# A change to a kernel

A Trainium2 kernel in raw Bass for eight cores. Each change is traced through the code before it is run; then its result is given, and at the end why.

## The inputs

The reference program's inputs, by name, type and shape, before any split over the cores:

~~~text
x: float32 [4, 128, 64, 160]
L0_conv_w1: float32 [128, 128]
L0_conv_b1: float32 [128]
L0_conv_g1: float32 [128]
L0_conv_be1: float32 [128]
L0_conv_m1: float32 [128]
L0_conv_v1: float32 [128]
L0_conv_off_w: float32 [27, 256, 3, 3]
L0_conv_off_b: float32 [27]
L0_conv_dcn_w: float32 [128, 128, 3, 3]
L0_conv_dcn_b: float32 [128]
L0_conv_g2: float32 [128]
L0_conv_be2: float32 [128]
L0_conv_m2: float32 [128]
L0_conv_v2: float32 [128]
L1_conv_kernel_td: float32 [128, 1, 9, 128]
L1_conv_kernel_dt: float32 [128, 1, 9, 128]
L1_conv_kernel_lr: float32 [128, 1, 9, 128]
L1_conv_kernel_rl: float32 [128, 1, 9, 128]
~~~

## The kernel

This version passes the check below.

~~~python
from contextlib import ExitStack
import numpy as np
import concourse.bass as bass
from concourse import mybir
F32 = mybir.dt.float32
I32 = mybir.dt.int32
U32 = mybir.dt.uint32
ALU = mybir.AluOpType
ACT = mybir.ActivationFunctionType
B, C, H, W = 4, 128, 64, 160
P = 128
CORES = 8
CORE_OF_IMAGE = (0, 2, 4, 6)
WP = W + 2
PADDED = (H + 2) * WP + 2
TAPS = 9
CORNERS = 4
PATCH = CORNERS * C
TABLE_W = W + 2
TABLE_ROWS = (H + 2) * TABLE_W
TR, TC = 4, 32
BLOCKS, JT = H // TR, W // TC
TILES = BLOCKS * JT
OFFS = 3 * TAPS
KX = 3
STRIDE = 32
SLOTS = 4
GROUP_TAPS = 3
PAIRED_TAPS = 6
FLIPS = 3
FLIP_ROWS = TR + 2
SP = 4
SW = W + 2 * SP
COL = H + 2 * SP
V_STEPS, H_STEPS = H - 1, W - 1
CUT_FIRST, CUT_STEPS = 100, 11
EPS = 1e-5
STATS = H // 2
N_CONST = 2 * P + JT * 2 * TAPS + OFFS
assert TR * TC == P and C == P and JT * TAPS <= P
def shape_constants():
    c = np.zeros((P, N_CONST), np.float32)
    c[:, 0:P] = np.eye(P, dtype=np.float32)
    c[:, P:2 * P] = np.kron(np.eye(C // 4), np.full((4, 4), 0.25))
    p, tap = np.arange(P), np.arange(TAPS)
    at = np.zeros((P, JT, 2, TAPS), np.float32)
    at[:, :, 0, :] = (p // TC)[:, None, None] + (tap // 3 - 1)
    at[:, :, 1, :] = (p % TC)[:, None, None] + (np.arange(JT) * TC)[None, :, None] + (tap % 3 - 1)
    c[:, 2 * P:N_CONST - OFFS] = at.reshape(P, -1)
    for kx in range(KX):
        c[kx * STRIDE:kx * STRIDE + OFFS, N_CONST - OFFS:] = np.eye(OFFS, dtype=np.float32)
    return c
def feat_units(b):
    return range(0, 3) if b == 0 else range(2 * b + 1, min(2 * b + 3, H // 2))
def first_fill(b):
    return sum(len(feat_units(k)) + 2 for k in range(b))
def build(nc, x, xflip, table, consts, params, w1t, offw, offb, dcnw, sweepw, out):
    with ExitStack() as ctx:
        def sb(name, shape, dt=F32):
            return ctx.enter_context(nc.sbuf_tensor(name, shape, dt))
        def sem(name):
            return ctx.enter_context(nc.semaphore(name))
        cst = sb("cst", [P, N_CONST])
        ident, avg4 = cst[:, 0:P], cst[:, P:2 * P]
        pixel_yx = cst[:, 2 * P:N_CONST - OFFS].rearrange("p (j n) -> p j n", j=JT)
        sum_kx = cst[0:KX * STRIDE, N_CONST - OFFS:]
        prm = sb("prm", [P, 10])
        w1_sb = sb("w1_sb", [P, C])
        w1r = sb("w1r", [P, C])
        offw_sb = sb("offw_sb", [P, 6, KX * STRIDE])
        offb_sb = sb("offb_sb", [P, OFFS])
        dcn_sb = sb("dcn_sb", [P, TAPS, C])
        mean_w = sb("mean_w", [P, JT, C])
        bn = sb("bn", [P, 8])
        inv1, inv2, c1, c2 = (bn[:, k:k + 1] for k in (2, 3, 4, 5))
        c1n = sb("c1n", [P, 1])
        ones = sb("ones", [P, P])
        inv2_diag = sb("inv2_diag", [P, P])
        stat = sb("stat", [P, STATS, 6])
        mv = sb("mv", [P, 2])
        dev = sb("dev", [P, 4])
        norm = sb("norm", [P, 2, 2])
        img = sb("img", [P, H, W])
        flip = sb("flip", [P, FLIPS, FLIP_ROWS * WP])
        featx = sb("featx", [P, PADDED])
        out_cols = featx[:, 0:W * H].rearrange("p (w h) -> p w h", h=H)
        ysb = sb("ysb", [P, JT, TR, TC])
        base = sb("base", [P, JT, OFFS])
        off = sb("off", [P, JT, OFFS])
        fl_i = sb("fl_i", [P, JT, 2 * TAPS], I32)
        gt = sb("gt", [P, JT, 2 * TAPS])
        fl = sb("fl", [P, JT, 2 * TAPS])
        frac = sb("frac", [P, JT, 2 * TAPS])
        row_no = sb("row_no", [P, JT, TAPS])
        mask = sb("mask", [P, JT, TAPS])
        wa = sb("wa", [P, JT, TAPS])
        wb = sb("wb", [P, JT, TAPS])
        low = sb("low", [P, JT, 2 * TAPS])
        idx = sb("idx", [P, 2, JT, TAPS], U32)
        wts = sb("wts", [P, 2, JT, TAPS, CORNERS])
        inside = sb("inside", [P, P])
        inside_t = sb("inside_t", [P, 2, P])
        corners = sb("corners", [P, SLOTS, TAPS, PATCH])
        all_corners = corners[:].rearrange("p s k n -> p (s k n)")
        sweep_w = all_corners[:, 0:TAPS * PATCH].rearrange("p (s k o) -> p s k o", s=4, o=C)
        state = all_corners[:, TAPS * PATCH:TAPS * PATCH + H * SW].rearrange("p (h w) -> p h w", w=SW)
        samp = sb("samp", [P, 3, GROUP_TAPS * P])
        dcn_mean = samp[:].rearrange("p u n -> p (u n)")[:, 0:JT * P].rearrange("p (j n) -> p j n", j=JT)
        pre = sb("pre", [P, 2, TR, TC])
        col = sb("col", [P, 2, COL])
        def bank(name):
            return ctx.enter_context(nc.psum_tensor(name, [P, 512], F32))
        turned = [bank(f"turned{u}") for u in range(3)]
        pacc = [bank(f"pacc{u}") for u in range(2)]
        pconv = [bank(f"pconv{u}") for u in range(2)]
        poff = bank("poff")
        psmall, pinside = pacc[1], poff[:, 2 * P:3 * P]
        const_in = sem("const_in")
        w1_in = sem("w1_in")
        offw_in = sem("offw_in")
        dcn_in = sem("dcn_in")
        sweep_w_in = [sem(f"sweep_w_in{s}") for s in range(4)]
        x_in = [sem(f"x_in{b}") for b in range(BLOCKS)]
        flip_in = [sem(f"flip_in{b}") for b in range(BLOCKS)]
        zeroed = sem("zeroed")
        bn_step = sem("bn_step")
        bn_root = sem("bn_root")
        stats_done = sem("stats_done")
        gn_step = sem("gn_step")
        avg_mm = sem("avg_mm")
        gn_root = sem("gn_root")
        norm_ready = sem("norm_ready")
        w1_scaled = sem("w1_scaled")
        c1_mm = sem("c1_mm")
        c1_ready = sem("c1_ready")
        dcn_scaled = sem("dcn_scaled")
        mean_mm = sem("mean_mm")
        mean_kept = sem("mean_kept")
        mean_turned = sem("mean_turned")
        mean_ready = sem("mean_ready")
        flip_ready = sem("flip_ready")
        conv_mm = sem("conv_mm")
        conv_kept = sem("conv_kept")
        off_mm = sem("off_mm")
        calc = sem("calc")
        off_ready = sem("off_ready")
        mask_ready = sem("mask_ready")
        idx_ready = sem("idx_ready")
        wts_ready = sem("wts_ready")
        inside_ready = sem("inside_ready")
        inside_mm = sem("inside_mm")
        inside_kept = sem("inside_kept")
        fetched = [[sem(f"fetched{s}_{u}") for u in range(3)] for s in range(SLOTS)]
        scaled = sem("scaled")
        blended = sem("blended")
        turn_mm = sem("turn_mm")
        samp_ready = sem("samp_ready")
        acc_mm = sem("acc_mm")
        acc_done = sem("acc_done")
        pre_ready = sem("pre_ready")
        inv2_ready = sem("inv2_ready")
        mid_ready = sem("mid_ready")
        pads_zero = sem("pads_zero")
        state_norm = sem("state_norm")
        row_mm = sem("row_mm")
        row_ready = sem("row_ready")
        col_mm = sem("col_mm")
        col_ready = sem("col_ready")
        col_kept = sem("col_kept")
        out_ready = sem("out_ready")
        out_saved = sem("out_saved")
        LEVELS = CORNERS - 1
        def tile_at(t):
            return divmod(t, JT)
        def pixels(image, t):
            b, j = tile_at(t)
            return image[:, b * TR:(b + 1) * TR, j * TC:(j + 1) * TC]
        def padded_rows(a, r0, r1):
            return a[:, r0 * WP:r1 * WP].rearrange("p (r w) -> p r w", w=WP)[:, :, 1:1 + W]
        def feat_bank(b, n):
            return turned[n] if b == 0 else pconv[n % 2]
        cuts = [*range(W, 16, -16), 16, 4, 0]
        stores = [(lo, hi) for hi, lo in zip(cuts, cuts[1:])]
        def row_of(sweep, t):
            return t + 1 if sweep == 0 else H - 2 - t
        def row_part(n, part):
            cut = CUT_FIRST - SP * (n % CUT_STEPS)
            return (0, cut) if part == 0 else (cut, W)
        def parts_needed(n, part):
            return 2 * n if part or n % CUT_STEPS == 0 else 2 * n - 1
        def col_of(sweep, t):
            return t + 1 if sweep == 2 else W - 2 - t
        norm_rows = [(0, 2), (2, 4), *((r, r + 4) for r in range(4, H, 4))]
        norm_waits = {1: 1, 2: 2, 4: 3, 8: len(norm_rows)}
        block = ctx.enter_context(nc.Block())
        @block.sync
        def _(sp):
            for b in range(BLOCKS):
                sp.dma_start(img[:, b * TR:(b + 1) * TR, :], x[:, b * TR:(b + 1) * TR, :]).then_inc(x_in[b], 16)
                if b == 0:
                    sp.dma_start(cst[:], consts).then_inc(const_in, 16)
                    sp.dma_start(prm[:], params).then_inc(const_in, 16)
                    sp.dma_start(offb_sb[:], offb.partition_broadcast(P)).then_inc(const_in, 16)
            sp.dma_start(w1_sb[:], w1t).then_inc(w1_in, 16)
            for b in range(BLOCKS):
                if b >= FLIPS:
                    sp.wait_ge(conv_mm, first_fill(b - FLIPS + 1))
                sp.dma_start(flip[:, b % FLIPS, :], xflip[:, b * TR * WP:(b * TR + FLIP_ROWS) * WP]).then_inc(flip_in[b], 16)
                if b == 0:
                    sp.dma_start(offw_sb[:], offw).then_inc(offw_in, 16)
                if b == 1:
                    sp.dma_start(dcn_sb[:], dcnw).then_inc(dcn_in, 16)
            sp.wait_ge(turn_mm, TILES - SLOTS + 1)
            for s in range(4):
                sp.dma_start(sweep_w[:, s], sweepw[:, s]).then_inc(sweep_w_in[s], 16)
            for n, (lo, hi) in enumerate(stores):
                sp.wait_ge(out_ready, W - lo)
                sp.dma_start(out[:, lo:hi, :], out_cols[:, lo:hi, :]).then_inc(out_saved, 16)
            sp.wait_ge(out_saved, 16 * len(stores))
        @block.gpsimd
        def _(pool):
            pool.memset(featx[:], 0.0).then_inc(zeroed, 1)
            for t in range(TILES):
                b, j = tile_at(t)
                s = t % SLOTS
                if j == 0:
                    pool.wait_ge(idx_ready, b + 1)
                if t >= SLOTS:
                    pool.wait_ge(turn_mm, t - SLOTS + 1)
                for k in range(TAPS):
                    u = k // GROUP_TAPS
                    pool.indirect_dma_start(
                        out=corners[:, s, k, :], out_offset=None, in_=table,
                        in_offset=bass.IndirectOffsetOnAxis(ap=idx[:, b % 2, j, k:k + 1], axis=0)).then_inc(fetched[s][u], 16)
            pool.wait_ge(turn_mm, TILES)
            pool.memset(state[:, :, 0:SP], 0.0).then_inc(pads_zero, 1)
            pool.memset(state[:, :, SP + W:SW], 0.0).then_inc(pads_zero, 1)
            pool.wait_ge(mid_ready, TILES)
            for n in range(W):
                w = W - 1 - n
                pool.wait_ge(col_ready, H_STEPS + 1 + n)
                pool.tensor_tensor(out_cols[:, w, :], img[:, :, w], col[:, (H_STEPS + n) % 2, SP:SP + H], ALU.add).then_inc(out_ready, 1)
        @block.tensor
        def _(pe):
            def group_average(n):
                for k in range(2):
                    pe.wait_ge(gn_step, 5 * n + 1 + 2 * k)
                    src = mv[:, 0:1] if k == 0 else dev[:, 1:2]
                    pe.matmul(psmall[:, k:k + 1], avg4, src, start=True, stop=True).then_inc(avg_mm, 1)
            def feats(b):
                n = first_fill(b)
                for i, unit in enumerate(feat_units(b)):
                    if b:
                        pe.wait_ge(conv_kept, n + i - 1)
                    pe.matmul(feat_bank(b, n + i)[:, 0:2 * W], w1r[:], img[:, 2 * unit:2 * unit + 2, :].rearrange("p r w -> p (r w)"),
                              start=True, stop=True).then_inc(conv_mm, 1)
            def offset_half(b, i, sources=(0, 1)):
                n = first_fill(b) + len(feat_units(b)) + i
                if 0 in sources:
                    pe.wait_ge(flip_ready, b + 1)
                if 1 in sources:
                    pe.wait_ge(conv_kept, n - i)
                for k in range(6):
                    if k // 3 in sources:
                        at = (2 * i + k % 3) * WP
                        if k < 3:
                            rows = flip[:, b % FLIPS, at:at + 2 * WP]
                        else:
                            rows = featx[:, b * TR * WP + at:b * TR * WP + at + 2 * WP]
                        mm = pe.matmul(pconv[n % 2][0:KX * STRIDE, 0:2 * WP], offw_sb[:, k, :], rows,
                                       start=(k == 0), stop=(k == 5))
                if 1 in sources:
                    mm.then_inc(conv_mm, 1)
            def keep_clock_up(n):
                for _ in range(n):
                    pe.matmul(poff[:, 0:2 * P], ident, cst[:, 0:2 * P], start=True, stop=True)
            def offsets(b):
                pe.wait_ge(conv_kept, first_fill(b + 1))
                if b:
                    pe.wait_ge(inside_kept, b)
                for j in range(JT):
                    mm = pe.matmul(poff[:, j * OFFS:(j + 1) * OFFS], ysb[0:KX * STRIDE, j].rearrange("p r c -> p (r c)"),
                                   sum_kx, start=True, stop=True)
                mm.then_inc(off_mm, 1)
            def turn_inside(b):
                pe.wait_ge(inside_ready, b + 1)
                pe.transpose(pinside, inside[:], ident).then_inc(inside_mm, 1)
            def turn(t):
                pe.wait_ge(blended, LEVELS * (t + 1))
                if t:
                    pe.wait_ge(samp_ready, t)
                else:
                    pe.wait_ge(mean_ready, 2)
                for k in range(TAPS):
                    u, i = divmod(k, GROUP_TAPS)
                    mm = pe.transpose(turned[u][:, i * P:(i + 1) * P], corners[:, t % SLOTS, k, 0:C], ident)
                mm.then_inc(turn_mm, 1)
            def product(t):
                b, j = tile_at(t)
                acc = pacc[t % 2][:, 0:P]
                if t >= 2:
                    pe.wait_ge(pre_ready, t - 1)
                if j == 0:
                    pe.wait_ge(inside_kept, b + 1)
                pe.matmul(acc, mean_w[:, j, :], inside_t[:, b % 2, :], start=True, stop=False)
                pe.matmul(acc, ident, padded_rows(featx, b * TR + 1, b * TR + 1 + TR)[:, :, j * TC:(j + 1) * TC],
                          start=False, stop=False)
                pe.wait_ge(samp_ready, t + 1)
                for k in range(TAPS):
                    u, i = divmod(k, GROUP_TAPS)
                    mm = pe.matmul(acc, dcn_sb[:, k, :], samp[:, u, i * P:(i + 1) * P], start=False, stop=(k == TAPS - 1))
                mm.then_inc(acc_mm, 1)
            pe.wait_ge(const_in, 48)
            pe.wait_ge(x_in[BLOCKS - 8], 16)
            keep_clock_up(10)
            group_average(0)
            pe.wait_ge(norm_ready, 1)
            pe.wait_ge(w1_in, 16)
            pe.matmul(psmall[:, 2:3], w1_sb[:], norm[:, 0, 1:2], start=True, stop=True).then_inc(c1_mm, 1)
            pe.wait_ge(w1_scaled, 1)
            feats(0)
            pe.wait_ge(offw_in, 16)
            for source in range(2):
                for i in range(2):
                    offset_half(0, i, (source,))
            offsets(0)
            pe.wait_ge(inv2_ready, 1)
            pe.matmul(psmall[:, P:2 * P], ones[:], inv2_diag[:], start=True, stop=True)
            pe.wait_ge(dcn_in, 16)
            for k in range(TAPS):
                mm = pe.matmul(psmall[:, 4 + k:5 + k], dcn_sb[:, k, :], norm[:, 0, 1:2], start=True, stop=True)
            mm.then_inc(mean_mm, 1)
            pe.wait_ge(mean_kept, 1 + JT)
            for j in range(JT):
                mm = pe.transpose(turned[j // 4][:, (j % 4) * P:(j % 4 + 1) * P], dcn_mean[:, j, :], ident)
            mm.then_inc(mean_turned, 1)
            turn_inside(0)
            feats(1)
            offset_half(1, 0)
            offset_half(1, 1)
            pe.wait_ge(dcn_scaled, 1)
            for t in range(TILES + 1):
                b, j = tile_at(t)
                if t >= 1:
                    product(t - 1)
                if b + 1 < BLOCKS and b and j == 0:
                    offset_half(b + 1, 1)
                if t < TILES:
                    turn(t)
                if b + 1 < BLOCKS:
                    if j == 0:
                        offsets(b + 1)
                    if j == 2:
                        turn_inside(b + 1)
                if b + 2 < BLOCKS:
                    if j == JT - 2:
                        feats(b + 2)
                    if j == JT - 1:
                        offset_half(b + 2, 0)
            keep_clock_up(4)
            group_average(1)
            keep_clock_up(2)
            pe.wait_ge(pads_zero, 2)
            pe.wait_ge(state_norm, 1)
            for sweep in range(2):
                pe.wait_ge(sweep_w_in[sweep], 16)
                for t in range(V_STEPS):
                    n = sweep * V_STEPS + t
                    prev = row_of(sweep, t - 1)
                    for part in range(2):
                        lo, hi = row_part(n, part)
                        if n:
                            pe.wait_ge(row_ready, parts_needed(n, part))
                        for k in range(TAPS):
                            for half in (slice(0, C // 2), slice(C // 2, C)):
                                mm = pe.matmul(turned[part][half, 0:hi - lo], sweep_w[:, sweep, k, half],
                                               state[:, prev, lo + k:hi + k], start=(k == 0), stop=(k == TAPS - 1))
                        mm.then_inc(row_mm, 1)
            for sweep in range(2, 4):
                pe.wait_ge(sweep_w_in[sweep], 16)
                for t in range(H_STEPS):
                    n = (sweep - 2) * H_STEPS + t
                    pe.wait_ge(col_ready, n + 1)
                    for k in range(TAPS):
                        for half in (slice(0, C // 2), slice(C // 2, C)):
                            mm = pe.matmul(turned[n % 2][half, 0:H], sweep_w[:, sweep, k, half], col[:, n % 2, k:k + H],
                                           start=(k == 0), stop=(k == TAPS - 1))
                    mm.then_inc(col_mm, 1)
                    pe.matmul(pacc[0][0:C // 2, 0:P], ident[:, 0:C // 2], ident, start=True, stop=True)
        @block.scalar
        def _(act):
            def root(n):
                act.wait_ge(gn_step, 5 * n + 4)
                act.activation(dev[:, 3:4], dev[:, 2:3], ACT.Sqrt).then_inc(gn_root, 1)
            def normalize_flip(b):
                rows = padded_rows(flip[:, b % FLIPS], 1 if b == 0 else 0, FLIP_ROWS - (1 if b == BLOCKS - 1 else 0))
                act.wait_ge(flip_in[b], 16)
                act.activation(rows, rows, ACT.Identity, bias=norm[:, 0, 1:2], scale=norm[:, 0, 0:1]).then_inc(flip_ready, 1)
            def keep_feats(b):
                n = first_fill(b)
                for i, unit in enumerate(feat_units(b)):
                    act.wait_ge(conv_mm, n + i + 1)
                    act.activation(padded_rows(featx, 2 * unit + 1, 2 * unit + 3),
                                   feat_bank(b, n + i)[:, 0:2 * W].rearrange("p (r w) -> p r w", w=W),
                                   ACT.Identity, bias=c1n[:], scale=inv1).then_inc(conv_kept, 1)
            def keep_half(b, i):
                n = first_fill(b) + len(feat_units(b)) + i
                if b:
                    act.wait_ge(off_mm, b)
                act.wait_ge(conv_mm, n + 1)
                for kx in range(KX):
                    part = slice(kx * STRIDE, (kx + 1) * STRIDE)
                    rows = pconv[n % 2][part, 0:2 * WP].rearrange("p (r w) -> p r w", w=WP)[:, :, kx:kx + W]
                    op = act.copy(ysb[part, :, 2 * i:2 * i + 2, :].rearrange("p j r c -> p r j c"),
                                  rows.rearrange("p r (j c) -> p r j c", c=TC))
                op.then_inc(conv_kept, 1)
            def masks(b):
                act.wait_ge(off_ready, b + 1)
                if b:
                    act.wait_ge(inside_ready, b)
                act.activation(mask[:], off[:, :, 2 * TAPS:OFFS], ACT.Sigmoid).then_inc(mask_ready, 1)
            def keep_inside(b):
                act.wait_ge(inside_mm, b + 1)
                act.copy(inside_t[:, b % 2, :], pinside).then_inc(inside_kept, 1)
            def scale_corner(t, u):
                b, j = tile_at(t)
                s = t % SLOTS
                if j == 0 and u == 0:
                    act.wait_ge(wts_ready, b + 1)
                act.wait_ge(fetched[s][u], 16 * GROUP_TAPS * (t // SLOTS + 1))
                for k in range(GROUP_TAPS * u, GROUP_TAPS * (u + 1)):
                    for c in range(2 if k < PAIRED_TAPS else 1):
                        corner = corners[:, s, k, c * C:(c + 1) * C]
                        op = act.activation(corner, corner, ACT.Copy, scale=wts[:, b % 2, j, k, c:c + 1])
                if u == 2:
                    op.then_inc(scaled, 1)
            def keep_samples(t):
                act.wait_ge(turn_mm, t + 1)
                if t:
                    act.wait_ge(acc_mm, t)
                for u in range(3):
                    op = act.copy(samp[:, u], turned[u][:, 0:GROUP_TAPS * P])
                op.then_inc(samp_ready, 1)
            def batch_norm(t):
                act.wait_ge(acc_mm, t + 1)
                if t >= 2:
                    act.wait_ge(mid_ready, t - 1)
                act.activation(pre[:, t % 2].rearrange("p r w -> p (r w)"), pacc[t % 2][:, 0:P], ACT.Relu, bias=c2).then_inc(pre_ready, 1)
            act.wait_ge(bn_step, 1)
            act.activation(bn[:, 6:8], bn[:, 0:2], ACT.Sqrt).then_inc(bn_root, 1)
            root(0)
            act.wait_ge(norm_ready, 1)
            act.wait_ge(zeroed, 2)
            normalize_flip(0)
            act.wait_ge(c1_ready, 1)
            keep_feats(0)
            keep_half(0, 0)
            keep_half(0, 1)
            masks(0)
            act.wait_ge(mean_turned, 1)
            for u in range(2):
                n = min(4, JT - 4 * u)
                act.copy(mean_w[:, 4 * u:4 * u + n, :].rearrange("p j o -> p (j o)"), turned[u][:, 0:n * P]).then_inc(mean_ready, 1)
            keep_inside(0)
            normalize_flip(1)
            keep_feats(1)
            keep_half(1, 0)
            keep_half(1, 1)
            for t in range(TILES + 3):
                b, j = tile_at(t)
                if t < TILES:
                    scale_corner(t, 0)
                if 2 <= t < TILES + 2:
                    keep_samples(t - 2)
                if b and b + 1 < BLOCKS:
                    if j == 0:
                        keep_feats(b + 1)
                    if j == 1:
                        keep_half(b + 1, 0)
                if b + 1 < BLOCKS and j == JT - 1:
                    keep_inside(b + 1)
                if t < TILES:
                    scale_corner(t, 1)
                if t >= 3:
                    batch_norm(t - 3)
                if t < TILES:
                    scale_corner(t, 2)
                if b and b + 1 < BLOCKS and j == 1:
                    keep_half(b + 1, 1)
                if b + 1 < BLOCKS and j == 2:
                    masks(b + 1)
                if b + 2 < BLOCKS and j == JT - 2:
                    normalize_flip(b + 2)
            root(1)
            act.wait_ge(norm_ready, 2)
            for r0, r1 in norm_rows:
                act.activation(state[:, r0:r1, SP:SP + W], img[:, r0:r1, :], ACT.Identity,
                               bias=norm[:, 1, 1:2], scale=norm[:, 1, 0:1]).then_inc(state_norm, 1)
            for t in range(H_STEPS):
                act.wait_ge(col_ready, t + 2)
                act.copy(state[:, :, SP + col_of(2, t)], col[:, (t + 1) % 2, SP:SP + H]).then_inc(col_kept, 1)
        @block.vector
        def _(dve):
            def group_norm(n):
                s0 = 5 * n
                dve.wait_ge(stats_done, BLOCKS * (n + 1))
                dve.bn_aggr(mv[:], stat[:].rearrange("p n s -> p (n s)")).then_inc(gn_step, 1)
                dve.wait_ge(gn_step, s0 + 1)
                dve.wait_ge(avg_mm, 2 * n + 1)
                dve.tensor_tensor(dev[:, 0:1], mv[:, 0:1], psmall[:, 0:1], ALU.subtract).then_inc(gn_step, 1)
                dve.wait_ge(gn_step, s0 + 2)
                dve.scalar_tensor_tensor(out=dev[:, 1:2], in0=dev[:, 0:1], scalar=dev[:, 0:1], in1=mv[:, 1:2],
                                         op0=ALU.mult, op1=ALU.add).then_inc(gn_step, 1)
                dve.wait_ge(avg_mm, 2 * n + 2)
                dve.tensor_scalar(dev[:, 2:3], psmall[:, 1:2], EPS, None, ALU.add).then_inc(gn_step, 1)
                dve.wait_ge(gn_root, n + 1)
                dve.reciprocal(norm[:, n, 0:1], dev[:, 3:4]).then_inc(gn_step, 1)
                dve.wait_ge(gn_step, s0 + 5)
                dve.scalar_tensor_tensor(out=norm[:, n, 1:2], in0=psmall[:, 0:1], scalar=-1.0, in1=norm[:, n, 0:1],
                                         op0=ALU.mult, op1=ALU.mult).then_inc(norm_ready, 1)
            links = [0]
            def link(op):
                links[0] += 1
                op.then_inc(calc, 1)
                dve.wait_ge(calc, links[0])
            ys, xs = slice(0, TAPS), slice(TAPS, 2 * TAPS)
            def row_numbers(b):
                y0 = float(b * TR)
                dve.wait_ge(off_mm, b + 1)
                link(dve.tensor_tensor(off[:], poff[:, 0:JT * OFFS].rearrange("p (j n) -> p j n", j=JT), base[:], ALU.add))
                dve.tensor_scalar(off[:, :, ys], off[:, :, ys], -1.0 - y0, H - y0, ALU.max, ALU.min)
                dve.tensor_scalar(off[:, :, xs], off[:, :, xs], -1.0, float(W), ALU.max, ALU.min).then_inc(off_ready, 1)
            def row_floors(b):
                dve.wait_ge(off_ready, b + 1)
                at = off[:, :, 0:2 * TAPS]
                link(dve.tensor_copy(fl_i[:], at))
                link(dve.tensor_copy(fl[:], fl_i[:]))
                link(dve.tensor_tensor(gt[:], fl[:], at, ALU.is_gt))
                link(dve.tensor_tensor(fl[:], fl[:], gt[:], ALU.subtract))
                dve.tensor_tensor(frac[:], at, fl[:], ALU.subtract)
                link(dve.scalar_tensor_tensor(out=row_no[:], in0=fl[:, :, ys], scalar=float(TABLE_W), in1=fl[:, :, xs],
                                              op0=ALU.mult, op1=ALU.add))
                dve.tensor_scalar(idx[:, b % 2], row_no[:], float((b * TR + 1) * TABLE_W + 1), None, ALU.add).then_inc(idx_ready, 1)
            def patch_weights(b):
                dve.wait_ge(mask_ready, b + 1)
                w = wts[:, b % 2]
                fy, fx = frac[:, :, ys], frac[:, :, xs]
                link(dve.tensor_tensor(wa[:], fx, mask[:], ALU.mult))
                link(dve.tensor_tensor(wb[:], mask[:], wa[:], ALU.subtract))
                dve.tensor_tensor(w[:, :, :, 3], fy, wa[:], ALU.mult)
                link(dve.tensor_tensor(w[:, :, :, 1], fy, wb[:], ALU.mult))
                dve.tensor_tensor(w[:, :, :, 2], wa[:], w[:, :, :, 3], ALU.subtract)
                dve.tensor_tensor(w[:, :, :, 0], wb[:], w[:, :, :, 1], ALU.subtract).then_inc(wts_ready, 1)
            def inside_weights(b):
                y0 = float(b * TR)
                if b:
                    dve.wait_ge(inside_mm, b)
                dve.tensor_scalar(low[:, :, ys], off[:, :, ys], -1.0, H - y0, ALU.mult, ALU.add)
                link(dve.tensor_scalar(low[:, :, xs], off[:, :, xs], -1.0, float(W), ALU.mult, ALU.add))
                dve.scalar_tensor_tensor(out=gt[:, :, ys], in0=off[:, :, ys], scalar=1.0 + y0, in1=low[:, :, ys], op0=ALU.add, op1=ALU.min)
                link(dve.scalar_tensor_tensor(out=gt[:, :, xs], in0=off[:, :, xs], scalar=1.0, in1=low[:, :, xs], op0=ALU.add, op1=ALU.min))
                link(dve.scalar_tensor_tensor(out=low[:, :, ys], in0=gt[:, :, ys], scalar=1.0, in1=mask[:], op0=ALU.min, op1=ALU.mult))
                dve.scalar_tensor_tensor(out=inside[:, 0:JT * TAPS].rearrange("p (j k) -> p j k", j=JT), in0=gt[:, :, xs], scalar=1.0,
                                         in1=low[:, :, ys], op0=ALU.min, op1=ALU.mult).then_inc(inside_ready, 1)
            def add_corner(t, c):
                b, j = tile_at(t)
                if c == 1:
                    dve.wait_ge(scaled, t + 1)
                    pairs = corners[:, t % SLOTS, 0:PAIRED_TAPS, :]
                    dve.tensor_tensor(pairs[:, :, 0:C], pairs[:, :, 0:C], pairs[:, :, C:2 * C], ALU.add)
                else:
                    dve.wait_ge(blended, LEVELS * t + c - 1)
                for k in range(PAIRED_TAPS if c == 1 else 0, TAPS):
                    tap = corners[:, t % SLOTS, k, :]
                    op = dve.scalar_tensor_tensor(out=tap[:, 0:C], in0=tap[:, c * C:(c + 1) * C],
                                                  scalar=wts[:, b % 2, j, k, c:c + 1], in1=tap[:, 0:C],
                                                  op0=ALU.mult, op1=ALU.add)
                op.then_inc(blended, 1)
            def finish_tile(t):
                dve.wait_ge(pre_ready, t + 1)
                dve.tensor_tensor(pixels(img, t), pixels(img, t), pre[:, t % 2], ALU.add).then_inc(mid_ready, 1)
            def block_stats(b):
                for i in range(2):
                    n = 2 * b + i
                    op = dve.bn_stats(stat[:, n, :], img[:, 2 * n:2 * n + 2, :].rearrange("p r w -> p (r w)"))
                op.then_inc(stats_done, 1)
            dve.memset(ones[:], 1.0)
            dve.memset(inside[:], 0.0)
            dve.memset(dcn_mean[:], 0.0)
            dve.memset(col[:], 0.0).then_inc(zeroed, 1)
            dve.wait_ge(const_in, 48)
            pr = prm[:].rearrange("p (l v) -> p l v", v=5)
            dve.tensor_scalar(bn[:, 0:2], pr[:, :, 4], EPS, None, ALU.add).then_inc(bn_step, 1)
            dve.wait_ge(bn_root, 1)
            dve.reciprocal(bn[:, 0:2], bn[:, 6:8]).then_inc(bn_step, 1)
            dve.wait_ge(bn_step, 2)
            dve.tensor_tensor(bn[:, 2:4], bn[:, 0:2], pr[:, :, 1], ALU.mult)
            dve.tensor_tensor(bn[:, 6:8], pr[:, :, 0], pr[:, :, 3], ALU.subtract).then_inc(bn_step, 1)
            dve.wait_ge(bn_step, 3)
            for l in range(2):
                dve.scalar_tensor_tensor(out=bn[:, 4 + l:5 + l], in0=bn[:, 6 + l:7 + l], scalar=bn[:, 2 + l:3 + l],
                                         in1=pr[:, l, 2:3], op0=ALU.mult, op1=ALU.add).then_inc(bn_step, 1)
            dve.tensor_copy(base[:], offb_sb[:].unsqueeze(1).to_broadcast([P, JT, OFFS])).then_inc(bn_step, 1)
            dve.wait_ge(bn_step, 6)
            dve.tensor_tensor(base[:, :, 0:2 * TAPS], base[:, :, 0:2 * TAPS], pixel_yx, ALU.add).then_inc(bn_step, 1)
            dve.wait_ge(bn_step, 7)
            dve.tensor_scalar(inv2_diag[:], ident, inv2, None, ALU.mult).then_inc(inv2_ready, 1)
            for b in range(BLOCKS):
                dve.wait_ge(x_in[b], 16)
                block_stats(b)
            group_norm(0)
            dve.wait_ge(norm_ready, 1)
            dve.wait_ge(w1_in, 16)
            dve.tensor_scalar(w1r[:], w1_sb[:], norm[:, 0, 0:1], None, ALU.mult).then_inc(w1_scaled, 1)
            dve.wait_ge(c1_mm, 1)
            dve.scalar_tensor_tensor(out=c1n[:], in0=psmall[:, 2:3], scalar=inv1, in1=c1, op0=ALU.mult, op1=ALU.add).then_inc(c1_ready, 1)
            row_numbers(0)
            row_floors(0)
            patch_weights(0)
            inside_weights(0)
            dve.wait_ge(mean_mm, 1)
            dve.scalar_tensor_tensor(out=dcn_sb[:], in0=dcn_sb[:], scalar=norm[:, 0, 0:1],
                                     in1=psmall[:, P:2 * P].unsqueeze(1).to_broadcast([P, TAPS, C]),
                                     op0=ALU.mult, op1=ALU.mult).then_inc(dcn_scaled, 1)
            dve.tensor_scalar(mean_w[:, 0, 0:TAPS], psmall[:, 4:4 + TAPS], inv2, None, ALU.mult).then_inc(mean_kept, 1)
            dve.wait_ge(mean_kept, 1)
            for j in range(JT):
                dve.tensor_copy(dcn_mean[:, j, j * TAPS:(j + 1) * TAPS], mean_w[:, 0, 0:TAPS]).then_inc(mean_kept, 1)
            for t in range(TILES + 3):
                b, j = tile_at(t)
                if t < TILES:
                    add_corner(t, 1)
                if t >= 3:
                    finish_tile(t - 3)
                if b + 1 < BLOCKS:
                    if j == 1:
                        row_numbers(b + 1)
                    if j == 2:
                        patch_weights(b + 1)
                if t < TILES:
                    add_corner(t, 2)
                if b + 1 < BLOCKS:
                    if j == 1:
                        row_floors(b + 1)
                    if j == 2:
                        inside_weights(b + 1)
                if t < TILES:
                    add_corner(t, 3)
                if b and j == 3:
                    dve.wait_ge(mid_ready, JT * b)
                    block_stats(b - 1)
            dve.wait_ge(mid_ready, TILES)
            block_stats(BLOCKS - 1)
            group_norm(1)
            for sweep in range(2):
                for t in range(V_STEPS):
                    n = sweep * V_STEPS + t
                    if sweep == 0 and row_of(sweep, t) in norm_waits:
                        dve.wait_ge(state_norm, norm_waits[row_of(sweep, t)])
                    for part in range(2):
                        lo, hi = row_part(n, part)
                        row = state[:, row_of(sweep, t), SP + lo:SP + hi]
                        dve.wait_ge(row_mm, 2 * n + part + 1)
                        dve.scalar_tensor_tensor(out=row, in0=turned[part][:, 0:hi - lo], scalar=0.0, in1=row,
                                                 op0=ALU.max, op1=ALU.add).then_inc(row_ready, 1)
            dve.wait_ge(row_ready, 4 * V_STEPS)
            dve.tensor_copy(col[:, 0, SP:SP + H], state[:, :, SP]).then_inc(col_ready, 1)
            for sweep in range(2, 4):
                for t in range(H_STEPS):
                    n = (sweep - 2) * H_STEPS + t
                    dve.wait_ge(col_mm, n + 1)
                    if sweep == 2 and t >= 2:
                        dve.wait_ge(col_kept, t - 1)
                    if sweep == 3:
                        if t == 0:
                            dve.wait_ge(col_kept, H_STEPS)
                        else:
                            dve.wait_ge(out_ready, t)
                    dve.scalar_tensor_tensor(out=col[:, (n + 1) % 2, SP:SP + H], in0=turned[n % 2][:, 0:H], scalar=0.0,
                                             in1=state[:, :, SP + col_of(sweep, t)], op0=ALU.max, op1=ALU.add).then_inc(col_ready, 1)
def patches(image):
    full = np.zeros((H + 3, W + 3, C), np.float32)
    full[1:1 + H, 1:1 + W] = image.transpose(1, 2, 0)
    rows = [full[dy:dy + H + 2, dx:dx + W + 2] for dx in range(2) for dy in range(2)]
    return np.concatenate(rows, -1).reshape(TABLE_ROWS, PATCH)
def kernel(x, L0_conv_w1, L0_conv_b1, L0_conv_g1, L0_conv_be1, L0_conv_m1, L0_conv_v1, L0_conv_off_w, L0_conv_off_b,
           L0_conv_dcn_w, L0_conv_dcn_b, L0_conv_g2, L0_conv_be2, L0_conv_m2, L0_conv_v2, L1_conv_kernel_td,
           L1_conv_kernel_dt, L1_conv_kernel_lr, L1_conv_kernel_rl):
    import concourse.bacc as bacc
    from concourse.bass_utils import run_bass_kernel_spmd
    order = np.concatenate([np.arange(0, 2 * TAPS, 2), np.arange(1, 2 * TAPS, 2), np.arange(2 * TAPS, OFFS)])
    offw = np.zeros((C, 2, 3, KX, STRIDE), np.float32)
    offw[..., :OFFS] = np.asarray(L0_conv_off_w)[order].reshape(OFFS, 2, C, 3, KX).transpose(2, 1, 3, 4, 0)
    weights = {
        "params": np.stack([np.asarray(a) for a in (
            L0_conv_b1, L0_conv_g1, L0_conv_be1, L0_conv_m1, L0_conv_v1,
            L0_conv_dcn_b, L0_conv_g2, L0_conv_be2, L0_conv_m2, L0_conv_v2)], 1),
        "w1t": np.asarray(L0_conv_w1).T,
        "offw": offw.reshape(C, 6, KX * STRIDE),
        "offb": np.asarray(L0_conv_off_b)[order],
        "dcnw": np.asarray(L0_conv_dcn_w).reshape(C, C, TAPS).transpose(1, 2, 0),
        "sweepw": np.stack([np.asarray(a)[:, 0].transpose(2, 1, 0) for a in (
            L1_conv_kernel_td, L1_conv_kernel_dt, L1_conv_kernel_lr, L1_conv_kernel_rl)], 1),
    }
    weights = {f"in_{k}": np.ascontiguousarray(a) for k, a in weights.items()}
    consts = {"in_consts": shape_constants()}
    x = np.asarray(x)
    images = []
    for im in range(B):
        flipped = x[im, :, :, ::-1]
        padded = np.zeros((C, PADDED), np.float32)
        padded[:, :(H + 2) * WP].reshape(C, H + 2, WP)[:, 1:1 + H, 1:1 + W] = flipped
        images.append({"in_x": np.ascontiguousarray(x[im]), "in_xflip": padded, "in_table": patches(flipped)})
    used = [{**images[im], **consts, **weights} for im in range(B)]
    spare = {k: consts.get(k, np.zeros_like(a)) for k, a in used[0].items()}
    in_maps = [used[CORE_OF_IMAGE.index(c)] if c in CORE_OF_IMAGE else spare for c in range(CORES)]
    nc = bacc.Bacc("TRN2", target_bir_lowering=False, num_devices=CORES)
    def given(name):
        a = used[0][f"in_{name}"]
        return nc.dram_tensor(f"in_{name}", a.shape, mybir.dt.from_np(a.dtype), kind="ExternalInput").ap()
    args = [given(n) for n in ("x", "xflip", "table", "consts", "params", "w1t", "offw", "offb", "dcnw", "sweepw")]
    out = nc.dram_tensor("out_0", (C, W, H), F32, kind="ExternalOutput").ap()
    build(nc, *args, out)
    r = run_bass_kernel_spmd(nc, in_maps, core_ids=list(range(CORES)))
    return np.stack([np.asarray(r.results[c]["out_0"]).transpose(0, 2, 1) for c in CORE_OF_IMAGE])
~~~

## The check

Each version is built for the chip and then run in the instruction-level simulator with its race detector on. The run must end, and the outputs must be finite and agree with the reference within bounds. A version can fail by a data race, a semaphore race, a deadlock, NaN or inf, wrong values, a read of memory that it has not written, or a refusal by the build. The simulator fills memory that was never written with NaN and refuses most reads of bytes that still belong to an earlier tile.

## Change 1, to the kernel above

~~~diff
--- before.py
+++ after.py
@@ -104,9 +104,9 @@
         all_corners = corners[:].rearrange("p s k n -> p (s k n)")
         sweep_w = all_corners[:, 0:TAPS * PATCH].rearrange("p (s k o) -> p s k o", s=4, o=C)
         state = all_corners[:, TAPS * PATCH:TAPS * PATCH + H * SW].rearrange("p (h w) -> p h w", w=SW)
-        samp = sb("samp", [P, 3, GROUP_TAPS * P])
-        dcn_mean = samp[:].rearrange("p u n -> p (u n)")[:, 0:JT * P].rearrange("p (j n) -> p j n", j=JT)
-        pre = sb("pre", [P, 2, TR, TC])
+        samp = sb("samp", [P, TAPS, 2, P])
+        dcn_mean = samp[:].rearrange("p k i n -> p (k i n)")[:, 0:JT * P].rearrange("p (j n) -> p j n", j=JT)
+        pre = sb("pre", [P, 2, 2, TR, TC])
         col = sb("col", [P, 2, COL])
         def bank(name):
             return ctx.enter_context(nc.psum_tensor(name, [P, 512], F32))
@@ -235,7 +235,7 @@
             pool.wait_ge(turn_mm, TILES)
             pool.memset(state[:, :, 0:SP], 0.0).then_inc(pads_zero, 1)
             pool.memset(state[:, :, SP + W:SW], 0.0).then_inc(pads_zero, 1)
-            pool.wait_ge(mid_ready, TILES)
+            pool.wait_ge(mid_ready, TILES // 2)
             for n in range(W):
                 w = W - 1 - n
                 pool.wait_ge(col_ready, H_STEPS + 1 + n)
@@ -295,20 +295,22 @@
                     u, i = divmod(k, GROUP_TAPS)
                     mm = pe.transpose(turned[u][:, i * P:(i + 1) * P], corners[:, t % SLOTS, k, 0:C], ident)
                 mm.then_inc(turn_mm, 1)
-            def product(t):
-                b, j = tile_at(t)
-                acc = pacc[t % 2][:, 0:P]
-                if t >= 2:
-                    pe.wait_ge(pre_ready, t - 1)
-                if j == 0:
-                    pe.wait_ge(inside_kept, b + 1)
-                pe.matmul(acc, mean_w[:, j, :], inside_t[:, b % 2, :], start=True, stop=False)
-                pe.matmul(acc, ident, padded_rows(featx, b * TR + 1, b * TR + 1 + TR)[:, :, j * TC:(j + 1) * TC],
-                          start=False, stop=False)
-                pe.wait_ge(samp_ready, t + 1)
+            def product(m):
+                acc = pacc[m % 2]
+                if m >= 2:
+                    pe.wait_ge(pre_ready, m - 1)
+                for i in range(2):
+                    b, j = tile_at(2 * m + i)
+                    half = acc[:, i * P:(i + 1) * P]
+                    if j == 0:
+                        pe.wait_ge(inside_kept, b + 1)
+                    pe.matmul(half, mean_w[:, j, :], inside_t[:, b % 2, :], start=(i == 0), stop=False)
+                    pe.matmul(half, ident, padded_rows(featx, b * TR + 1, b * TR + 1 + TR)[:, :, j * TC:(j + 1) * TC],
+                              start=False, stop=False)
+                pe.wait_ge(samp_ready, 2 * m + 2)
                 for k in range(TAPS):
-                    u, i = divmod(k, GROUP_TAPS)
-                    mm = pe.matmul(acc, dcn_sb[:, k, :], samp[:, u, i * P:(i + 1) * P], start=False, stop=(k == TAPS - 1))
+                    mm = pe.matmul(acc[:, 0:2 * P], dcn_sb[:, k, :], samp[:, k].rearrange("p i n -> p (i n)"),
+                                   start=False, stop=(k == TAPS - 1))
                 mm.then_inc(acc_mm, 1)
             pe.wait_ge(const_in, 48)
             pe.wait_ge(x_in[BLOCKS - 8], 16)
@@ -341,8 +343,8 @@
             pe.wait_ge(dcn_scaled, 1)
             for t in range(TILES + 1):
                 b, j = tile_at(t)
-                if t >= 1:
-                    product(t - 1)
+                if t % 2 == 0 and t >= 2:
+                    product(t // 2 - 1)
                 if b + 1 < BLOCKS and b and j == 0:
                     offset_half(b + 1, 1)
                 if t < TILES:
@@ -436,16 +438,17 @@
                     op.then_inc(scaled, 1)
             def keep_samples(t):
                 act.wait_ge(turn_mm, t + 1)
-                if t:
-                    act.wait_ge(acc_mm, t)
+                if t >= 2:
+                    act.wait_ge(acc_mm, t // 2)
                 for u in range(3):
-                    op = act.copy(samp[:, u], turned[u][:, 0:GROUP_TAPS * P])
+                    op = act.copy(samp[:, GROUP_TAPS * u:GROUP_TAPS * (u + 1), t % 2, :],
+                                  turned[u][:, 0:GROUP_TAPS * P].rearrange("p (k n) -> p k n", n=P))
                 op.then_inc(samp_ready, 1)
-            def batch_norm(t):
-                act.wait_ge(acc_mm, t + 1)
-                if t >= 2:
-                    act.wait_ge(mid_ready, t - 1)
-                act.activation(pre[:, t % 2].rearrange("p r w -> p (r w)"), pacc[t % 2][:, 0:P], ACT.Relu, bias=c2).then_inc(pre_ready, 1)
+            def batch_norm(m):
+                act.wait_ge(acc_mm, m + 1)
+                if m >= 2:
+                    act.wait_ge(mid_ready, m - 1)
+                act.activation(pre[:, m % 2].rearrange("p i r w -> p (i r w)"), pacc[m % 2][:, 0:2 * P], ACT.Relu, bias=c2).then_inc(pre_ready, 1)
             act.wait_ge(bn_step, 1)
             act.activation(bn[:, 6:8], bn[:, 0:2], ACT.Sqrt).then_inc(bn_root, 1)
             root(0)
@@ -481,8 +484,8 @@
                     keep_inside(b + 1)
                 if t < TILES:
                     scale_corner(t, 1)
-                if t >= 3:
-                    batch_norm(t - 3)
+                if t >= 4 and t % 2 == 0:
+                    batch_norm(t // 2 - 2)
                 if t < TILES:
                     scale_corner(t, 2)
                 if b and b + 1 < BLOCKS and j == 1:
@@ -576,9 +579,12 @@
                                                   scalar=wts[:, b % 2, j, k, c:c + 1], in1=tap[:, 0:C],
                                                   op0=ALU.mult, op1=ALU.add)
                 op.then_inc(blended, 1)
-            def finish_tile(t):
-                dve.wait_ge(pre_ready, t + 1)
-                dve.tensor_tensor(pixels(img, t), pixels(img, t), pre[:, t % 2], ALU.add).then_inc(mid_ready, 1)
+            def finish_pair(m):
+                dve.wait_ge(pre_ready, m + 1)
+                for i in range(2):
+                    t = 2 * m + i
+                    op = dve.tensor_tensor(pixels(img, t), pixels(img, t), pre[:, m % 2, i], ALU.add)
+                op.then_inc(mid_ready, 1)
             def block_stats(b):
                 for i in range(2):
                     n = 2 * b + i
@@ -626,12 +632,12 @@
             dve.wait_ge(mean_kept, 1)
             for j in range(JT):
                 dve.tensor_copy(dcn_mean[:, j, j * TAPS:(j + 1) * TAPS], mean_w[:, 0, 0:TAPS]).then_inc(mean_kept, 1)
-            for t in range(TILES + 3):
+            for t in range(TILES + 4):
                 b, j = tile_at(t)
                 if t < TILES:
                     add_corner(t, 1)
-                if t >= 3:
-                    finish_tile(t - 3)
+                if t >= 5 and t % 2 == 1:
+                    finish_pair((t - 5) // 2)
                 if b + 1 < BLOCKS:
                     if j == 1:
                         row_numbers(b + 1)
@@ -646,10 +652,10 @@
                         inside_weights(b + 1)
                 if t < TILES:
                     add_corner(t, 3)
-                if b and j == 3:
-                    dve.wait_ge(mid_ready, JT * b)
+                if b and j == JT - 1:
+                    dve.wait_ge(mid_ready, (JT * b + 1) // 2)
                     block_stats(b - 1)
-            dve.wait_ge(mid_ready, TILES)
+            dve.wait_ge(mid_ready, TILES // 2)
             block_stats(BLOCKS - 1)
             group_norm(1)
             for sweep in range(2):
~~~

### Trace

1. The hunks in order.
- `samp` goes from [P,3,384] to [P,9,2,128], `dcn_mean` is re-viewed on it, and `pre` gains a pair axis.
- The pool's `mid_ready` target becomes 40 (`TILES` = 80).
- `product` takes a pair m, writing columns 0:256 of `pacc[m % 2]`, and is called at even t ≥ 2.
- `keep_samples` waits `acc_mm` at `t // 2` and writes `samp[:, 3u:3u+3, t % 2, :]`.
- `batch_norm` takes a pair, at even t ≥ 4.
- `finish_pair` runs at odd t ≥ 5, in a loop of `TILES + 4`.
- `block_stats` moves to j == 4 with target `(JT * b + 1) // 2`, and the final wait becomes 40.

2. Space. `samp` grows by 4608 bytes per partition and `pre` by 1024. The big tensors are corners 73728, featx 42776, img 40960, flip 11664 and samp 9216. With every other tensor added the sum is about 204468 bytes. The usable space is about 208 KiB, leaving about 8.4 KB, so it fits. No PSUM bank is added.

3. Shapes. The `keep_samples` output is [P,3,128] with a step of 256, and its input view is [P,3,128]. `samp[:, k]` flattens to 256 contiguous columns, matching `acc[:, 0:2 * P]`. `pre[:, m % 2]` flattens to 256, matching `pacc[m % 2][:, 0:2 * P]`. In `finish_pair`, `pre[:, m % 2, i]` is [P,4,32], the shape of `pixels`. In these hunks ScalarE and VectorE touch PSUM and SBUF only in fp32. All are legal.

4. Does the second half, with `start=(i == 0)` false, add onto stale PSUM? The Trainium skill's PSUM page says a `first_mm` matmul clears the bits of the whole 2 KiB bank over the quadrants written, and that a later matmul overwrites where the bit is clear. For m = 0, half 0's mean matmul clears all 512 columns and sets 0:128; the identity matmul adds there. Half 1's mean matmul finds 128:256 clear and overwrites; its identity matmul adds. The nine wide matmuls then find all 256 bits set and add. Only one start occurs per pair, so no half loses a partial sum. The arithmetic is right.

5. Can columns 128:256 of `pacc[1]` still be in use as `psmall` at m = 1? VectorE reads `psmall[:, P:2 * P]` in the op that increments `dcn_scaled`, and PE has `pe.wait_ge(dcn_scaled, 1)` before the tile loop. The tap columns 4:13 are read before `mean_kept` 1, which PE awaits as `1 + JT`. At the end, `group_average(1)` waits `gn_step` 6, which follows `mid_ready` 40 and so the last `batch_norm`. Both ends are ordered.

6. PSUM reuse. `product(m)` waits `pre_ready` ≥ m − 1, which is `batch_norm(m - 2)` complete on the same bank. For m = 2 that is 1; for m = 39 it is 38. While `product(m)` writes, `batch_norm(m - 1)` reads the other bank. No bank is met by two engines.

7. `samp` reuse. `keep_samples(2)` waits `acc_mm` 1, i.e. `product(0)` finished; `keep_samples(3)` also waits 1; `keep_samples(78)` waits 39. `product(m)` waits `samp_ready` 2m + 2, so both halves are written. `dcn_mean` aliases the first 640 columns; its transposes finish at `mean_turned`, which ScalarE awaits before any `keep_samples`. Every byte is written before it is read.

8. `pre` reuse. `batch_norm(m)` waits `mid_ready` m − 1, which is `finish_pair(m - 2)`. Only the second add increments, but the PSUM page calls the VectorE queue strict FIFO, and the second add reads and writes other pixels; both precede the increment in that queue. `block_stats` follows a `mid_ready` wait. Closed.

9. Does a pair that straddles blocks break `inside_t`? m = 2 holds tile 4 (b 0) and tile 5 (b 1, j 0), so the second half waits `inside_kept` 2. `keep_inside(1)` runs on ScalarE at t = 4, and `product(2)` is at PE t = 6. The overwrite `keep_inside(b + 1)` at t = 5b + 4 reuses the buffer of block b − 1, whose last tile is 5b − 1. Earlier in that iteration `keep_samples(5b + 2)` waited `acc_mm` ≥ (5b + 2)//2, while tile 5b − 1 needs (5b + 1)//2. Covered for b odd and even.

10. Deadlock, PE against ScalarE. PE at t = 2m + 2 waits `keep_samples(2m + 1)`, which ScalarE does at 2m + 3. That needs `turn(2m + 1)`, an earlier PE iteration, and `acc_mm` m, also earlier. Before it, ScalarE's `batch_norm(m - 1)` at 2m + 2 needs `product(m - 1)` at PE 2m. `offsets(b + 1)` at PE 5b waits `keep_half(b + 1, 1)` at ScalarE 5b + 1; a `batch_norm` there needs a product at PE 5b − 1, already issued. `keep_half(b + 1, 0)` needs only earlier halves. No cycle.

11. Deadlock, VectorE. `finish_pair(m)` at 2m + 5 waits `batch_norm(m)` at ScalarE 2m + 4, while that waits `finish_pair(m - 2)` at VectorE 2m + 1. First: m = 0 at t = 5. Last: `batch_norm(39)` at t = 82, inside `range(TILES + 3)`; `finish_pair(39)` at t = 83, inside `range(TILES + 4)`. The counts reach 40 everywhere.

12. `block_stats` at t = 5b + 4. For b = 1, t = 9: target 3, and `finish_pair(2)` is issued at t = 9 beforehand. For b = 2, t = 14: target 5, with pairs 0 to 4 issued by t = 13. For b = 15, t = 79: target 38, with m = 37 issued at t = 79. Block 15 follows after the final wait of 40. `stats_done` totals 32, as `group_norm(1)` requires.

13. The pool's `out_cols` overwrites `featx`, last read by `product(39)`; `mid_ready` 40 follows that product. `img` writes for a tile follow its product, which on PE's queue follows every `feats` reading those rows. The poff use at the end follows `inside_kept` 16, awaited in pair 37. No order was lost with the removed calls.

14. No fault was found. The riskiest access is the half-1 matmul without start in a shared bank, closed by `start=(i == 0)` being issued first in that bank after `pe.wait_ge(pre_ready, m - 1)`. The forecast is a pass.

Verdict before the run: it passes the check (chance of passing: 91 in 100).

### Result

The version passed the check. It also gave the right result on a Trainium2 chip.

## Why change 1 passed

A near version deadlocked:

~~~text
DeadlockException: Deadlock detected!
simulate(): machine quiescent with 36 timeline(s) still parked — deadlock:
  core 0 I-109: parked on SemWait { wait: SyncWait { sync_type: semaphore, id: 196, ant_name: Some("out_ready"), wait_mode: sem_ge_imm, wait_value: Some(16), wait_reg: None }, receive_overhead_ns: 0 }
  core 0 I-18186: parked on SemWait { wait: SyncWait { sync_type: semaphore, id: 144, ant_name: Some("gn_step"), wait_mode: sem_ge_imm, wait_value: Some(9), wait_reg: None }, receive_overhead_ns: 8 }
[cut]
~~~

From that version to this one:

~~~diff
--- before.py
+++ after.py
@@ -633,5 +633,5 @@
             for j in range(JT):
                 dve.tensor_copy(dcn_mean[:, j, j * TAPS:(j + 1) * TAPS], mean_w[:, 0, 0:TAPS]).then_inc(mean_kept, 1)
-            for t in range(TILES + 3):
+            for t in range(TILES + 4):
                 b, j = tile_at(t)
                 if t < TILES:
~~~

The tightest place is the drain of the pair pipeline. The change moves the add from `finish_tile(t - 3)` to `finish_pair((t - 5) // 2)` at odd t, so pair 39, the last of `TILES // 2` = 40, falls at t = 83. `for t in range(TILES + 4)` runs t to 83 and reaches it. `batch_norm(39)` falls at t = 82, inside ScalarE's `range(TILES + 3)`.

In the near version VectorE's loop also ends at 82, so its last call is `finish_pair(38)` at t = 81 and `mid_ready` stops at 39. `dve.wait_ge(mid_ready, TILES // 2)` then asks for 40 from increments that the same engine never issues. VectorE parks there, since nothing else raises `mid_ready`; the cut message does not print that wait.

The printed waits fit. `gn_step` at 9 is `5 * n + 4` in `root(1)`, fed by `group_norm(1)` behind the stuck wait. `out_ready` at 16 is the first store, `W - lo` = 160 - 144, which needs the sweeps.

The rule is in the code: a wait's target must not exceed the increments the loop bounds issue. The in-loop `block_stats` waits ask for at most 38, so they pass even there.

The trace in hindsight. The forecast was right. Step 11 decided it: it ran the last trips of both loops, put `batch_norm(39)` at t = 82 and `finish_pair(39)` at t = 83, and set them against each loop's bound, which is exactly where the near version broke. Step 12 closed the moved `block_stats` waits with targets 3, 5 and 38, and these recount. Step 14 named the half-1 matmul without start as the riskiest access rather than the loop end; step 4 had closed it by the skill's bank-wide clearing rule, and the correct result on the chip settles it. The space total of 204468 bytes in step 2 recounts. One clause of step 10 is too narrow: `keep_half(b + 1, 0)` does not need only earlier halves, since it also waits `off_mm` at b + 1, raised by `offsets(b)` at PE t = 5b − 5; that is earlier too, so the step's conclusion stands.

To carry over. When a per-tile software pipeline is regrouped into pairs, compute the trip at which each engine's last pair falls and compare it with that engine's own loop bound, and the total of its increments with every final wait.
